# A change to a kernel

A Trainium2 kernel in Tile for eight cores. Each change is traced through the code before it is run; then its result is given, and at the end why.

## The inputs

From the reference program:

~~~python
kernel_name = 'mk_xattn_ffn_d1_seqx_r4_12f050'
~~~

The reference program's inputs, by name, type and shape, before any split over the cores:

~~~text
x: bfloat16 [8, 256, 512]
ctx_2048: bfloat16 [8, 256, 512]
L0_xattn_time_decay: bfloat16 [512]
L0_xattn_time_first: bfloat16 [512]
L0_ffn_gate_kernel: bfloat16 [512, 8]
L0_ffn_wi_0: bfloat16 [8, 512, 512]
L0_ffn_wi_1: bfloat16 [8, 512, 512]
L0_ffn_wo: bfloat16 [8, 512, 512]
~~~

## The kernel

This version passes the check below.

~~~python
import concourse.bass as bass
from concourse import mybir
from concourse.libnrt import PhysicalAddress, get_dma_mask_from_physical, logical_to_physical_core_id
from concourse.masks import make_identity
F32 = mybir.dt.float32
F16 = mybir.dt.float16
BF = mybir.dt.bfloat16
I32 = mybir.dt.int32
ALU = mybir.AluOpType
ACT = mybir.ActivationFunctionType
AX = mybir.AxisListType
ET = mybir.EngineType
EPS = 1e-5
T, C, E = 256, 512, 8
CH = 64
OC = 32
NOV = 12
NM = 8
SL = E * CH + NM * OC
def input_shard_spec():
    b = ("core_a", "core_b", "hbm")
    return {"x": (b, None, None), "ctx_2048": (b, None, None)}
def kernel(tc, ins, outs):
    nc = tc.nc
    x, ctx = ins["x"], ins["ctx_2048"]
    td, tf = ins["L0_xattn_time_decay"], ins["L0_xattn_time_first"]
    gate = ins["L0_ffn_gate_kernel"]
    wi0, wi1, wo = ins["L0_ffn_wi_0"], ins["L0_ffn_wi_1"], ins["L0_ffn_wo"]
    out = outs[0]
    V, S, G, PE = nc.vector, nc.scalar, nc.gpsimd, nc.tensor
    with (
        tc.sbuf_pool(name="c", bufs=1) as cp,
        tc.sbuf_pool(name="w", bufs=1) as wp,
        tc.psum_pool(name="acc", bufs=1) as acc,
        tc.psum_pool(name="ps", bufs=2) as ps,
    ):
        mine = [cp.tile([128, 256], BF, name=f"mine{q}") for q in range(4)]
        xs = cp.tile([128, 2, C], BF, name="xs")
        xn = cp.tile([128, 2, C], BF, name="xn")
        x1s = cp.tile([128, 2, C], F32, name="x1s")
        wi = [wp.tile([128, E, 4, 512], BF, name=f"wi{u}", offset=E * 4096 * u) for u in range(2)]
        wos = [wp.tile([128, E, 4, 256], BF, name=f"wos{h}", offset=E * 8192 + E * 2048 * h) for h in range(2)]
        idf = cp.tile([128, 128], F32, name="idf")
        idb = cp.tile([128, 128], BF, name="idb")
        one = cp.tile([128, 128], BF, name="one")
        tri = cp.tile([128, 128], BF, name="tri")
        io64 = cp.tile([128, CH, E], BF, name="io64")
        iov = cp.tile([128, NOV * OC], F16, name="iov")
        io7 = cp.tile([1, NOV, 1], F32, name="io7")
        one9 = cp.tile([128, E + 1], F32, name="one9")
        thr = cp.tile([128, 1, 6], F32, name="thr")
        nch = cp.tile([128, E + 1], F32, name="nch")
        mk = cp.tile([128, 2, E], BF, name="mk")
        cw = cp.tile([128, 2, E], BF, name="cw")
        def small(shape, name, dt=F32):
            return cp.tile(shape, dt, name=name)
        with tc.manual_schedule():
            with tc.sbuf_pool(name="k", bufs=1) as kp:
                S.preload_act_table_set("natural_log_exp_and_others")
                cs = kp.tile([128, 2, C], BF, name="cs")
                tds, tfs = kp.tile([128, 4], BF, name="tds"), kp.tile([128, 4], BF, name="tfs")
                gs = kp.tile([128, 4, E], BF, name="gs")
                nc.sync.dma_start(out=xs[:, 0, :], in_=x[0, 0:128, :])
                S.dma_start(out=xs[:, 1, :], in_=x[0, 128:256, :])
                nc.sync.dma_start(out=cs[:], in_=ctx[0].rearrange("(i p) c -> p i c", p=128))
                S.dma_start(out=tds[:], in_=td.rearrange("(p j) -> p j", j=4))
                S.dma_start(out=tfs[:], in_=tf.rearrange("(p j) -> p j", j=4))
                nc.sync.dma_start(out=gs[:], in_=gate.rearrange("(p j) e -> p j e", j=4))
                for u, w in enumerate((wi0, wi1)):
                    for e in range(E):
                        nc.sync.dma_start(out=wi[u][:, e], in_=w[e].rearrange("(p k) m -> p k m", k=4))
                for h in range(2):
                    for e in range(E):
                        nc.sync.dma_start(out=wos[h][:, e],
                                          in_=wo[e, :, 256 * h:256 * h + 256].rearrange("(p k) m -> p k m", k=4))
                epsc = cp.tile([128, 1], F32, name="epsc")
                V.memset(one[:], 1.0)
                V.memset(epsc[:], EPS)
                V.memset(one9[:], 1.0)
                V.memset(nch[:, 0:1], 0.0)
                for k in range(6):
                    G.memset(thr[:, :, k], CH + OC * k + 0.5)
                make_identity(nc, idf[:])
                G.memset(tri[:], 1.0)
                G.affine_select(out=tri[:], in_=tri[:], pattern=[[1, 128]], compare_op=ALU.is_ge, fill=0.0, base=0, channel_multiplier=-1)
                V.tensor_copy(idb[:], idf[:])
                aa = kp.tile([128, 4, T + 1], F32, name="aa")
                bb = kp.tile([128, 4, T + 1], F32, name="bb")
                G.memset(bb[:, :, 0], 1e-35)
                def warm(n):
                    wu = ps.tile([128, 4, 128], F32, name="h")
                    for _ in range(n):
                        PE.matmul(wu[:], one[:], one[:].unsqueeze(1).to_broadcast([128, 4, 128]), start=True, stop=True)
                warm(10)
                kn = kp.tile([128, 2, C], F32, name="kn")
                mv = kp.tile([128, 2, 2], F32, name="mv")
                lv = kp.tile([128, 2], F32, name="lv")
                rs = kp.tile([128, 2], F32, name="rs")
                st = kp.tile([128, 2, 6], F32, name="st")
                for i in range(2):
                    V.bn_stats(st[:, i, :], xs[:, i, :])
                    V.bn_aggr(mv[:, i, :], st[:, i, :])
                    S.activation(lv[:, i:i + 1], mv[:, i, 1:2], ACT.Ln, bias=epsc[:])
                    S.activation(rs[:, i:i + 1], lv[:, i:i + 1], ACT.Exp, scale=-0.5)
                for i in range(2):
                    V.tensor_scalar(kn[:, i, :], xs[:, i, :], mv[:, i, 0:1], rs[:, i:i + 1], ALU.subtract, ALU.mult)
                etd, ew = kp.tile([128, 4], F32, name="etd"), kp.tile([128, 4], F32, name="ew")
                tfc, eu = kp.tile([128, 4], F32, name="tfc"), kp.tile([128, 4], F32, name="eu")
                G.tensor_scalar(tfc[:], tfs[:], 64.0, None, ALU.min)
                S.activation(etd[:], tds[:], ACT.Exp)
                S.activation(eu[:], tfc[:], ACT.Exp)
                S.activation(ew[:], etd[:], ACT.Exp, scale=-1.0)
                deu = kp.tile([128, 4, 128], F32, name="deu")
                for j in range(4):
                    (V if j < 2 else G).tensor_scalar(deu[:, j, :], idf[:], eu[:, j:j + 1], None, ALU.mult)
                vT = kp.tile([128, 4, T], BF, name="vT")
                xT = kp.tile([128, 4, T], BF, name="xT")
                vps = ps.tile([128, 4, T], BF, name="y")
                for j in range(4):
                    for i in range(2):
                        PE.transpose(vps[:, j, 128 * i:128 * i + 128], cs[:, i, j::4], idb[:])
                S.copy(vT[:], vps[:])
                kT = [ps.tile([128, 2, T], F32, name="g") for _ in range(2)]
                for i in range(2):
                    for j in range(4):
                        PE.transpose(kT[j // 2][:, j % 2, 128 * i:128 * i + 128], kn[:, i, j::4], idf[:])
                gm = ps.tile([128, 1, E], F32, name="y")
                for j in range(4):
                    PE.matmul(gm[:, 0, :], one[:], gs[:, j, :], start=(j == 0), stop=(j == 3))
                gc = kp.tile([128, 4, E + 1], F32, name="gc")
                gch = kp.tile([128, 2, 4, E + 1], BF, name="gch")
                G.memset(gc[:, :, E:], -1.0 / C)
                G.memset(gch[:, 0, :, E:], -1.0 / C)
                G.memset(gch[:, 1, :, E:], 0.0)
                G.tensor_scalar(aa[:, :, 0], vT[:, :, 0], 1e-35, None, ALU.mult)
                nm = kp.tile([128, 4], F32, name="nm")
                ek = kp.tile([128, 4, T], F32, name="ek")
                ev = kp.tile([128, 4, T], F32, name="ev")
                yT = kp.tile([128, 4, T], F32, name="yT")
                yh = kp.tile([128, 4, T], BF, name="yh")
                yl = kp.tile([128, 4, T], BF, name="yl")
                ld = kp.tile([128, 4, T], F32, name="ld")
                num = kp.tile([128, 4, T], F32, name="num")
                for h in range(2):
                    V.tensor_reduce(nm[:, 2 * h:2 * h + 2], kT[h][:], AX.X, ALU.max, negate=True)
                    for j in (2 * h, 2 * h + 1):
                        S.activation(ek[:, j, :], kT[h][:, j % 2, :], ACT.Exp, bias=nm[:, j:j + 1])
                        G.tensor_tensor(ev[:, j, :], ek[:, j, :], vT[:, j, :], ALU.mult)
                xps = ps.tile([128, 4, T], BF, name="y")
                x1 = [acc.tile([128, C], F32, name=f"x1_{i}") for i in range(2)]
                def scan(dst, src, j):
                    V.tensor_tensor_scan(dst[:, j, 1:], ew[:, j:j + 1].to_broadcast([128, T]), src[:, j, :], 0.0, ALU.mult, ALU.add)
                def den(j):
                    d = ps.tile([128, T], F32, name="h")
                    PE.matmul(d[:], deu[:, j, :], ek[:, j, :], start=True, stop=False)
                    PE.matmul(d[:], idf[:], bb[:, j, :T], start=False, stop=True)
                    S.activation(ld[:, j, :], d[:], ACT.Ln)
                    S.activation(ld[:, j, :], ld[:, j, :], ACT.Exp, scale=-1.0)
                def fin(j):
                    V.scalar_tensor_tensor(num[:, j, :], ev[:, j, :], eu[:, j:j + 1], aa[:, j, :T], ALU.mult, ALU.add)
                    (V if j == 3 else G).tensor_tensor(yT[:, j, :], num[:, j, :], ld[:, j, :], ALU.mult)
                def split(j):
                    S.copy(yh[:, j, :], yT[:, j, :])
                    G.tensor_tensor(yl[:, j, :], yT[:, j, :], yh[:, j, :], ALU.subtract)
                for j in range(4):
                    for i in range(2):
                        PE.transpose(xps[:, j, 128 * i:128 * i + 128], xs[:, i, j::4], idb[:])
                S.copy(xT[:], xps[:])
                scan(bb, ek, 0)
                V.scalar_tensor_tensor(gc[:, :, :E], gm[:].to_broadcast([128, 4, E]), -1.0 / C, gs[:], ALU.mult, ALU.add)
                scan(bb, ek, 1)
                V.tensor_copy(gch[:, 0, :, :E], gc[:, :, :E])
                den(0)
                scan(aa, ev, 0)
                V.tensor_tensor(gch[:, 1, :, :E], gc[:, :, :E], gch[:, 0, :, :E], ALU.subtract)
                den(1)
                fin(0)
                scan(bb, ek, 2)
                split(0)
                den(2)
                scan(aa, ev, 1)
                fin(1)
                scan(bb, ek, 3)
                S.copy(yh[:, 1, :], yT[:, 1, :])
                den(3)
                scan(aa, ev, 2)
                G.tensor_tensor(yl[:, 1, :], yT[:, 1, :], yh[:, 1, :], ALU.subtract)
                fin(2)
                scan(aa, ev, 3)
                fin(3)
                for i in range(2):
                    PE.matmul(x1[i][:], idb[:], xs[:, i, :], start=True, stop=False)
                lg = [ps.tile([128, E + 1], F32, name="y") for _ in range(2)]
                def addy(j):
                    for i in range(2):
                        for k, yy in enumerate((yh, yl)):
                            PE.matmul(x1[i][:, j::4], yy[:, j, 128 * i:128 * i + 128], idb[:], start=False, stop=False)
                def lgy(j):
                    for i in range(2):
                        for k, (yy, h) in enumerate(((yh, 0), (yh, 1), (yl, 0))):
                            PE.matmul(lg[i][:], yy[:, j, 128 * i:128 * i + 128], gch[:, h, j, :], start=False, stop=False)
                for i in range(2):
                    for j in range(4):
                        for h in range(2):
                            PE.matmul(lg[i][:], xT[:, j, 128 * i:128 * i + 128], gch[:, h, j, :], start=(j == 0 and h == 0), stop=False)
                for j in range(2):
                    addy(j)
                    lgy(j)
                for j in (2, 3):
                    for i in range(2):
                        PE.matmul(lg[i][:], yT[:, j, 128 * i:128 * i + 128], gc[:, j, :], start=False, stop=(j == 3))
                for i in range(2):
                    for j in (2, 3):
                        PE.matmul(x1[i][:, j::4], yT[:, j, 128 * i:128 * i + 128], idf[:], start=False, stop=(j == 3))
                top = small([128, 2, 8], "top")
                for i in range(2):
                    V.max(top[:, i, :], lg[i][:, :E])
                for i in range(2):
                    V.tensor_scalar(mk[:, i, :], lg[i][:, :E], top[:, i, 1:2], None, ALU.is_ge)
                rt = ps.tile([128, 3, E], F32, name="g")
                PE.matmul(rt[:, 0, :], tri[:], mk[:, 0, :], start=True, stop=True)
                PE.matmul(rt[:, 1, :], one[:], mk[:, 0, :], start=True, stop=False)
                PE.matmul(rt[:, 1, :], tri[:], mk[:, 1, :], start=False, stop=True)
                PE.matmul(rt[:, 2, :], one[:], mk[:, 0, :], start=True, stop=False)
                PE.matmul(rt[:, 2, :], one[:], mk[:, 1, :], start=False, stop=True)
                mv2, lv2, rs2, nb2, nm2 = small([128, 2], "mv2"), small([128, 2], "lv2"), small([128, 2], "rs2"), small([128, 1], "nb2"), small([128, 1], "nm2")
                st2, ss = small([128, 6], "st2"), small([128, 1], "ss")
                sq = kp.tile([128, C], BF, name="sq")
                warm(8)
                S.copy(nm2[:], lg[1][:, E:])
                V.bn_stats(st2[:], x1[0][:])
                S.activation(sq[:], x1[1][:], ACT.Square, bias=nm2[:], accum_out=ss[:])
                V.bn_aggr(mv2[:], st2[:])
                S.activation(lv2[:, 1:], ss[:], ACT.Ln, bias=epsc[:], scale=1.0 / C)
                S.activation(rs2[:, 1:], lv2[:, 1:], ACT.Exp, scale=-0.5)
                S.activation(lv2[:, :1], mv2[:, 1:], ACT.Ln, bias=epsc[:])
                S.activation(rs2[:, :1], lv2[:, :1], ACT.Exp, scale=-0.5)
                S.activation(nb2[:], nm2[:], ACT.Copy, scale=rs2[:, 1:])
                G.iota(io64[:], pattern=[[1, CH], [0, E]], base=1, channel_multiplier=0, allow_small_or_imprecise_dtypes=True)
                G.iota(iov[:], pattern=[[1, NOV * OC]], base=1 + CH, channel_multiplier=0, allow_small_or_imprecise_dtypes=True)
                G.iota(io7[:, :, 0], pattern=[[1, NOV]], base=0, channel_multiplier=0, allow_small_or_imprecise_dtypes=True)
            with tc.sbuf_pool(name="m", bufs=1) as mp, tc.sbuf_pool(name="r", bufs=2) as rp:
                P = mp.tile([128, 2, SL], BF, name="P")
                Pw = mp.tile([128, 2, SL], BF, name="Pw")
                CT = mp.tile([128, 6, T], BF, name="CT")
                gT = mp.tile([128, E, 4, CH], BF, name="gT")
                pm = small([128, 2, E], "pm", BF)
                V.tensor_tensor(pm[:], rt[:, 0:2, :], mk[:], ALU.mult)
                cmp3 = small([128, E, 6], "cmp3")
                Pr = P[:, :, :E * CH].rearrange("p i (s e) -> p i s e", e=E)
                for i in range(2):
                    V.tensor_tensor(Pr[:, i], io64[:], pm[:, i, :].unsqueeze(1).to_broadcast([128, CH, E]), ALU.is_equal)
                S.activation(xn[:, 1, :], x1[1][:], ACT.Identity, bias=nb2[:], scale=rs2[:, 1:])
                V.tensor_scalar(xn[:, 0, :], x1[0][:], mv2[:, 0:1], rs2[:, :1], ALU.subtract, ALU.mult)
                nv = small([128, 2], "nv")
                V.scalar_tensor_tensor(nv[:], top[:, :, 0], -1.0, rs2[:], ALU.mult, ALU.mult)
                V.tensor_tensor(cmp3[:], rt[:, 2, :].unsqueeze(2).to_broadcast([128, E, 6]), thr[:].to_broadcast([128, E, 6]), ALU.is_gt)
                ee = small([128, 2, E], "ee")
                em = small([128, 2, E], "em")
                z, rz = small([128, 2], "z"), small([128, 2], "rz")
                def eexp(i):
                    S.activation(ee[:, i, :], lg[i][:, :E], ACT.Exp, bias=nv[:, i:i + 1], scale=rs2[:, i:i + 1])
                eexp(0)
                xg = {}
                def gather(b):
                    if b:
                        t = mp.tile([128, 4, 128], BF, name="xg", bufs=3)
                        xg[b] = [t[:, k, :] for k in range(4)]
                    else:
                        tt = [mp.tile([128, 2, 128], BF, name=f"xga{a}") for a in range(2)]
                        xg[b] = [tt[k // 2][:, k % 2, :] for k in range(4)]
                    if b:
                        g = ps.tile([128, 4, 128], F32, name="g")
                        gk = [g[:, k, :] for k in range(4)]
                    else:
                        g2 = [ps.tile([128, 2, 128], F32, name=n) for n in ("g", "h")]
                        gk = [g2[k // 2][:, k % 2, :] for k in range(4)]
                    for k in range(4):
                        for i in range(2):
                            m = Pr[:, i, :, 2 * b:2 * b + 2].rearrange("p s e -> p e s") if b < 4 else P[:, i, 128 * b:128 * b + 128]
                            PE.matmul(gk[k], xn[:, i, k::4], m, start=(i == 0), stop=(i == 1))
                    if b == 0:
                        V.tensor_copy(tt[0][:], g2[0][:])
                        S.copy(tt[1][:], g2[1][:])
                    elif b == 1:
                        V.tensor_copy(t[:], g[:])
                    else:
                        S.copy(t[:], g[:])
                inc = small([128, E + 1], "inc")
                t1, sv, tv = small([128, 2, E], "t1"), small([128, 2, E], "sv"), small([128, 2, 8], "tv")
                cmp_ = small([1, NOV, E], "cmp")
                eid, eidi = small([1, NOV], "eid"), small([1, NOV + 1], "eidi", I32)
                gather(0)
                eexp(1)
                dum = small([128, 2], "dum")
                S.activation(dum[:], ee[:, :, 0], ACT.Silu)
                V.tensor_reduce(nch[:, 1:], cmp3[:], AX.X, ALU.add)
                gather(1)
                V.tensor_tensor_scan(inc[:], one9[:], nch[:], 0.0, ALU.mult, ALU.add)
                V.tensor_tensor(cmp_[:], inc[0:1, 1:].unsqueeze(1).to_broadcast([1, NOV, E]), io7[:].to_broadcast([1, NOV, E]), ALU.is_le)
                V.scalar_tensor_tensor(t1[:], inc[:, :E].unsqueeze(1).to_broadcast([128, 2, E]), float(OC), pm[:], ALU.mult, ALU.add)
                V.tensor_reduce(eid[:], cmp_[:], AX.X, ALU.add)
                V.scalar_tensor_tensor(sv[:], pm[:], CH + 0.5, t1[:], ALU.is_gt, ALU.mult)
                V.tensor_scalar(eidi[:, :NOV], eid[:], float(E - 1), None, ALU.min)
                V.tensor_copy(eidi[:, NOV:], inc[0:1, E:])
                ld_ = dict(min_val=0, max_val=E - 1, skip_runtime_bounds_check_because="a count of at most 8, cut to 7")
                ldn = dict(min_val=0, max_val=NOV, skip_runtime_bounds_check_because="no routing needs more chunks")
                regs = nc.values_load_multi_w_load_instructions(eidi[0:1, :NM], engines=[ET.DVE, ET.Pool], **ld_)[1]
                for i in range(2):
                    V.max(tv[:, i, :], sv[:, i, :])
                def s1(c):
                    h = ps.tile([128, 2, 4, CH], F32, name="h")
                    xc = [t[:, CH * (c % 2):CH * (c % 2) + CH] for t in xg[c // 2]]
                    for u in range(2):
                        for m in range(4):
                            for k in range(4):
                                PE.matmul(h[:, u, m, :], wi[u][:, c, k, m::4], xc[k], start=(k == 0), stop=(k == 3))
                    s = rp.tile([128, 4, CH], BF, name="s")
                    S.activation(s[:], h[:, 0], ACT.Silu)
                    V.tensor_tensor(gT[:, c], h[:, 1], s[:], ALU.mult)
                pt = mp.tile([128, 2, 2, NM * OC], BF, name="pt")
                ws = small([128, 2, 2], "ws")
                wj = small([128, 2, 2, E], "wj")
                def pov(i):
                    for r in range(2):
                        V.tensor_scalar(pt[:, i, r, :], iov[:, :NM * OC], tv[:, i, r:r + 1], None, ALU.is_equal)
                    V.tensor_tensor(P[:, i, E * CH:], pt[:, i, 0, :], pt[:, i, 1, :], ALU.add)
                wq, woq = {}, {}
                def cpi(g, u, c, eng):
                    if (g, u) not in wq:
                        wq[g, u] = mp.tile([128, 4, 4, 512], BF, name="wq", bufs=NQ)
                    o, w = wq[g, u][:, c], wi[u][:, bass.ds(regs[4 * g + c], 1)].rearrange("p o k m -> p (o k) m")
                    (eng.copy if eng is S else eng.tensor_copy)(o, w)
                def cpo(g, h, c, eng):
                    if h not in woq:
                        woq[h] = mp.tile([128, 2, 4, 4, 256], BF, name="wq", bufs=NQ)
                    w = wos[h][:, bass.ds(regs[4 * g + c], 1)].rearrange("p o k m -> p (o k) m")
                    eng.tensor_copy(woq[h][:, g % 2, c], w)
                sg, gg, gD, tps = {}, {}, {}, {}
                def grp(g, xt):
                    hh = [ps.tile([128, 512], F32, name="h") for _ in range(2)]
                    for u in range(2):
                        for k in range(4):
                            for c in range(4):
                                PE.matmul(hh[u][32 * c:32 * c + 32, :], xt[k][:, 32 * c:32 * c + 32], wq[g, u][:, c, k, :], start=(k == 0), stop=(k == 3), tile_position=(0, 32 * c))
                    sg[g] = rp.tile([128, 512], BF, name="sg")
                    gg[g] = rp.tile([128, 512], BF, name="gg")
                    S.activation(sg[g][:], hh[0][:], ACT.Silu)
                    V.tensor_tensor(gg[g][:], hh[1][:], sg[g][:], ALU.mult)
                def grt(g):
                    tps[g] = ps.tile([128, 4, 128], BF, name="g")
                    for k in range(4):
                        PE.transpose(tps[g][:, k, :], gg[g][:, k::4], idb[:])
                    gD[g] = rp.tile([128, 4, 128], BF, name="gD")
                    S.copy(gD[g][:], tps[g][:])
                NQ = 4
                for a in ((0, 0, 2), (0, 0, 3), (1, 0, 2), (1, 0, 3), (0, 1, 3), (1, 1, 3)):
                    cpi(*a, G)
                s1(0)
                gather(2)
                V.tensor_tensor(em[:], ee[:], mk[:], ALU.mult)
                pov(0)
                s1(1)
                V.tensor_reduce(z[:], em[:], AX.X, ALU.add)
                pov(1)
                s1(2)
                cpi(0, 0, 0, V)
                V.reciprocal(rz[:], z[:])
                s1(3)
                gather(3)
                cpi(0, 0, 1, V)
                V.tensor_tensor(cw[:], em[:], rz[:].unsqueeze(2).to_broadcast([128, 2, E]), ALU.mult)
                V.tensor_tensor(wj[:, 0], sv[:, 0, :].unsqueeze(1).to_broadcast([128, 2, E]), tv[:, 0, 0:2].unsqueeze(2).to_broadcast([128, 2, E]), ALU.is_equal)
                s1(4)
                cpi(1, 0, 0, V)
                V.tensor_tensor(wj[:, 1], sv[:, 1, :].unsqueeze(1).to_broadcast([128, 2, E]), tv[:, 1, 0:2].unsqueeze(2).to_broadcast([128, 2, E]), ALU.is_equal)
                V.tensor_tensor(wj[:, 0], wj[:, 0], cw[:, 0, :].unsqueeze(1).to_broadcast([128, 2, E]), ALU.mult)
                s1(5)
                gather(4)
                gather(5)
                cpi(1, 0, 1, V)
                cpi(0, 1, 0, V)
                V.tensor_tensor(wj[:, 1], wj[:, 1], cw[:, 1, :].unsqueeze(1).to_broadcast([128, 2, E]), ALU.mult)
                s1(6)
                cpi(0, 1, 1, V)
                cpi(0, 1, 2, V)
                V.tensor_reduce(ws[:], wj[:], AX.X, ALU.add)
                s1(7)
                for i in range(2):
                    G.tensor_tensor(Pw[:, i, :E * CH].rearrange("p (s e) -> p s e", e=E), Pr[:, i], cw[:, i, :].unsqueeze(1).to_broadcast([128, CH, E]), ALU.mult)
                def pwo(dst, src, i):
                    for r in range(2):
                        S.activation(src[:, i, r, :], src[:, i, r, :], ACT.Copy, scale=ws[:, i, r:r + 1])
                    G.tensor_tensor(dst, src[:, i, 0, :], src[:, i, 1, :], ALU.add)
                def ctt(b0, n):
                    pp = ps.tile([128, n, T], BF, name="g")
                    for b in range(n):
                        for i in range(2):
                            if b0:
                                PE.transpose(pp[:, b, 128 * i:128 * i + 128], Pw[:, i, 128 * (b0 + b):128 * (b0 + b) + 128], idb[:])
                            else:
                                for a in range(2):
                                    PE.transpose(pp[64 * a:64 * a + 64, b, 128 * i:128 * i + 128], Pw[:, i, 2 * b + a:E * CH:E], idb[:], tile_position=(0, 64 * a))
                    S.copy(CT[:, b0:b0 + n], pp[:])
                ysb, fo = [None] * 2, [None] * 2
                def s2(h, q2):
                    y = ps.tile([128, 2, 256], F32, name="y")
                    for q in (2 * q2, 2 * q2 + 1):
                        for k in range(4):
                            for a in range(2):
                                c = 2 * q + a
                                PE.matmul(y[64 * a:64 * a + 64, q % 2, :], gT[:, c, k, :], wos[h][:, c, k, :], start=(k == 0), stop=(k == 3), tile_position=(0, 64 * a))
                    S.copy(ysb[h][:, 2 * q2:2 * q2 + 2, :], y[:])
                def s2d(h):
                    y = ps.tile([128, 2, 256], F32, name="y")
                    for g in range(2):
                        for k in range(4):
                            for c in range(4):
                                PE.matmul(y[32 * c:32 * c + 32, g, :], gD[g][:, k, 32 * c:32 * c + 32], woq[h][:, g, c, k, :], start=(k == 0), stop=(k == 3), tile_position=(0, 32 * c))
                    S.copy(ysb[h][:, 4:, :], y[:])
                def comb(h, qs, part=0, ii=(0, 1)):
                    if part != 2 and 1 in ii:
                        fo[h][1] = ps.tile([128, 256], F32, name="h")
                    for i in ii:
                        for n, q in enumerate(qs):
                            PE.matmul(fo[h][i][:], CT[:, q, 128 * i:128 * i + 128], ysb[h][:, q, :], start=(n == 0 and part != 2), stop=(n == len(qs) - 1 and part != 1))
                        if part != 1:
                            V.tensor_tensor(mine[2 * h + i][:], fo[h][i][:], x1s[:, i, 256 * h:256 * h + 256], ALU.add)
                for h in range(2):
                    ysb[h] = mp.tile([128, 6, 256], BF, name="ysb", bufs=2)
                for c in range(3):
                    cpi(1, 1, c, V)
                s2(0, 0)
                grp(0, xg[4])
                for i in range(2):
                    pwo(Pw[:, i, E * CH:], pt, i)
                grt(0)
                for c in range(4):
                    cpo(0, 0, c, V)
                for c in range(4):
                    cpo(1, 0, c, G if c == 3 else V)
                grp(1, xg[5])
                for i in range(2):
                    S.copy(x1s[:, i, :], x1[i][:])
                for h in range(2):
                    fo[h] = [acc.tile([128, 256], F32, name=f"x1_{h}"), None]
                s2(0, 1)
                grt(1)
                ctt(0, 4)
                ctt(4, 2)
                s2d(0)
                for g in range(2):
                    for c in range(4):
                        cpo(g, 1, c, G if c == 3 else V)
                s2(1, 0)
                comb(0, range(6))
                s2d(1)
                s2(1, 1)
                comb(1, (0, 1, 4, 5), 1, (0,))
                comb(1, (2, 3), 2, (0,))
                comb(1, range(6), 0, (1,))
        every = [wp.tile([128, 8, 256], BF, name=f"every{q}", offset=4096 * q) for q in range(4)]
        with tc.collective(replica_groups=[list(range(8))], shared_outs=[e[:] for e in every], sems=4) as cc:
            for arm in tc.SwitchCoreId([ET.Pool], n=128):
                base = arm.logical - arm.logical % 8
                rank = arm.logical % 8
                dst = logical_to_physical_core_id(base, arm.node_id_4, trn_type="TRN2")
                pa = PhysicalAddress.from_phys(dst)
                mask = get_dma_mask_from_physical(arm.pa.phys, dst)
                if rank:
                    for q in range(4):
                        cc.remote_dma(every[q][:, rank], mine[q][:], remote_sem=cc.sems[q], pid=pa.pnc, routing_id=pa.rid, dma_engine_mask=mask)
                else:
                    cc.wait_entry_barrier(synchronizes=[every[0][:]])
                    for q in range(4):
                        total = sum(
                            get_dma_mask_from_physical(logical_to_physical_core_id(base + r, arm.node_id_4, trn_type="TRN2"), dst).bit_count()
                            for r in range(1, 8)
                        )
                        cc.wait_inc(cc.sems[q], total, acquire=[every[q][:]])
        pid = nc.sync.partition_id()
        with tc.If(pid == 0):
            for q in range(4):
                h, i = q // 2, q % 2
                o = out[:, 128 * i:128 * i + 128, 256 * h:256 * h + 256]
                nc.sync.dma_start(out=o[0], in_=mine[q][:])
                nc.sync.dma_start(out=o[1:].rearrange("b p f -> p b f"), in_=every[q][:, 1:, :])
~~~

## The check

Each version is built for the chip and then run in the instruction-level simulator with its race detector on. The run must end, and the outputs must be finite and agree with the reference within bounds. A version can fail by a data race, a semaphore race, a deadlock, NaN or inf, wrong values, a read of memory that it has not written, or a refusal by the build. The simulator fills memory that was never written with NaN and refuses most reads of bytes that still belong to an earlier tile. Tile gives a tile its slot at its first write; tiles of one tag take their slots in the order in which the code first writes them, while other ready work may be reordered; a deadlock over slots is found when the kernel is built.

## Change 1, to the kernel above

~~~diff
--- before.py
+++ after.py
@@ -426,6 +426,42 @@
                             PE.matmul(fo[h][i][:], CT[:, q, 128 * i:128 * i + 128], ysb[h][:, q, :], start=(n == 0 and part != 2), stop=(n == len(qs) - 1 and part != 1))
                         if part != 1:
                             V.tensor_tensor(mine[2 * h + i][:], fo[h][i][:], x1s[:, i, 256 * h:256 * h + 256], ALU.add)
+                def more():
+                    o = NM * OC
+                    for i in range(2):
+                        for r in range(2):
+                            V.tensor_scalar(pt[:, i, r, :128], iov[:, o:], tv[:, i, r:r + 1], None, ALU.is_equal)
+                        V.tensor_tensor(P[:, i, SL - 128:], pt[:, i, 0, :128], pt[:, i, 1, :128], ALU.add)
+                        for r in range(2):
+                            V.tensor_scalar(pt[:, i, r, :128], pt[:, i, r, :128], ws[:, i, r:r + 1], None, ALU.mult)
+                        V.tensor_tensor(Pw[:, i, SL - 128:], pt[:, i, 0, :128], pt[:, i, 1, :128], ALU.add)
+                    r2 = nc.values_load_multi_w_load_instructions(eidi[0:1, NM:NOV], engines=[ET.DVE], **ld_)[1]
+                    for u in range(2):
+                        wq[2, u] = mp.tile([128, 4, 4, 512], BF, name="wq", bufs=NQ)
+                        for c in range(4):
+                            V.tensor_copy(wq[2, u][:, c], wi[u][:, bass.ds(r2[c], 1)].rearrange("p o k m -> p (o k) m"))
+                    gather(5)
+                    grp(2, xg[5])
+                    grt(2)
+                    w2 = mp.tile([128, 2, 4, 4, 256], BF, name="wq", bufs=NQ)
+                    for h in range(2):
+                        for c in range(4):
+                            V.tensor_copy(w2[:, h, c], wos[h][:, bass.ds(r2[c], 1)].rearrange("p o k m -> p (o k) m"))
+                    y2, c2 = rp.tile([128, 512], BF, name="sg"), rp.tile([128, 512], BF, name="gg")
+                    y = ps.tile([128, 2, 256], F32, name="y")
+                    for h in range(2):
+                        for k in range(4):
+                            for c in range(4):
+                                PE.matmul(y[32 * c:32 * c + 32, h, :], gD[2][:, k, 32 * c:32 * c + 32], w2[:, h, c, k, :], start=(k == 0), stop=(k == 3), tile_position=(0, 32 * c))
+                    S.copy(y2[:], y[:].rearrange("p h d -> p (h d)"))
+                    pp = ps.tile([128, T], BF, name="g")
+                    for i in range(2):
+                        PE.transpose(pp[:, 128 * i:128 * i + 128], Pw[:, i, SL - 128:], idb[:])
+                    S.copy(c2[:, :T], pp[:])
+                    for i in range(2):
+                        f = ps.tile([128, 512], F32, name="g")
+                        PE.matmul(f[:], c2[:, 128 * i:128 * i + 128], y2[:], start=True, stop=True)
+                        V.tensor_tensor(x1s[:, i, :], f[:], x1s[:, i, :], ALU.add)
                 for h in range(2):
                     ysb[h] = mp.tile([128, 6, 256], BF, name="ysb", bufs=2)
                 for c in range(3):
@@ -434,6 +470,7 @@
                 grp(0, xg[4])
                 for i in range(2):
                     pwo(Pw[:, i, E * CH:], pt, i)
+                s2(0, 1)
                 grt(0)
                 for c in range(4):
                     cpo(0, 0, c, V)
@@ -444,7 +481,6 @@
                     S.copy(x1s[:, i, :], x1[i][:])
                 for h in range(2):
                     fo[h] = [acc.tile([128, 256], F32, name=f"x1_{h}"), None]
-                s2(0, 1)
                 grt(1)
                 ctt(0, 4)
                 ctt(4, 2)
@@ -453,6 +489,9 @@
                     for c in range(4):
                         cpo(g, 1, c, G if c == 3 else V)
                 s2(1, 0)
+                nov = nc.values_load_multi_w_load_instructions(eidi[0:1, NOV:], engines=[ET.PE, ET.Activation, ET.DVE], **ldn)[1][0]
+                with tc.If(nov > NM):
+                    more()
                 comb(0, range(6))
                 s2d(1)
                 s2(1, 1)
~~~

### Trace

1. Hunks in order.
   - Hunk 1 defines `more()`. It touches `pt`, the last 128 columns of `P` and `Pw`, `iov[:, 256:]`, `eidi[0:1, 8:12]`, tag `wq` (three more tiles), `xg` (one more), `sg`/`gg` (two more each), `gD` (one more), PSUM tags `g`, `h`, `y`, and `x1s`.
   - Hunks 2 and 3 move `s2(0, 1)` from after `grp(1, xg[5])` and the `x1s` copies to between `pwo` and `grt(0)`.
   - Hunk 4 loads `nov` from `eidi[0:1, NOV:]` on PE, Activation and DVE, then runs `more()` under `tc.If(nov > NM)`, between `s2(1, 0)` and `comb(0, range(6))`.

2. Moved `s2(0, 1)`. It reads `gT[:, c]` for c = 4..7, all written by `s1(7)` at the latest, and `wos[0]`, loaded by DMA. It writes a `y` tile of 2*256*4 = 2048 bytes, one bank, and copies it to `ysb[0][:, 2:4, :]`. The `y` tag has two slots; `s2(0, 0)` holds one until its own `S.copy`, which comes earlier. The next `y` user is `s2d(0)`. Nothing between needs its result before it is issued. The move is harmless.

3. Indices and values in `more()`. `SL = 8*64 + 8*32 = 768`, so `SL - 128:` is 640:768, the same columns `gather(5)` reads as `128 * b:128 * b + 128`. `iov` has 12*32 = 384 columns from value 65; `iov[:, 256:]` is 128 columns holding 321..448, exact in fp16. `sv` is `32*inc + pm`, with pm ≥ 65 for an overflow, so chunks 8..11 map to exactly these values. `eidi` is 13 wide; `eidi[:, :NOV]` and `eidi[:, NOV:]` are both written by V before. `ws` is reduced before `s2(0, 0)`. Every name read has a writer.

4. Is overwriting `P`, `pt`, `Pw` at that place safe? `P[:, i, 640:]` was last read by the first `gather(5)`. `pt` was last read by `pwo`. `Pw[:, i, 640:]` was last read by `ctt(4, 2)`, issued before the branch. These are the same tiles, so Tile records the write-after-read dependences. The contribution is added to `x1s`, which `comb` reads afterwards, so the arithmetic placement is also right.

5. Tag `wq`, `NQ = 4`. First writes: (0,0) slot 0, (1,0) slot 1, (0,1) slot 2, (1,1) slot 3, then `woq[0]` slot 0 and `woq[1]` slot 2, both after `grp(0)`. In `more()`: `wq[2,0]` and `wq[2,1]` need two slots: of the tiles (1,0), (0,1) and (1,1) the last reader is `grp(1, xg[5])`, before the branch. `w2` needs a further slot: `woq[0]`'s last reader is `s2d(0)`, before the branch. `woq[1]` is still live for `s2d(1)`, but its slot is not needed. Sizes agree: 4*4*512 = 2*4*4*256 = 8192 elements. This tag closes.

6. Tag `xg`, `bufs=3`. b = 1, 2, 3 take slots 0, 1, 2; b = 4 and 5 take 0 and 1 after `s1(3)` and `s1(5)`. The sixth tile wants slot 2, of `xg[3]`, last read by `s1(7)`. That is earlier, so it is free.

7. Tags `sg` and `gg`, pool `rp`, `bufs=2`. `sg[0]` is read by the V multiply in `grp(0)`, `gg[0]` by the transposes of `grt(0)`; group 1 likewise. All finish before the branch. `sg[2]`/`gg[2]` take slot 0 and `y2`/`c2` take slot 1. Both are the same [128, 512] BF shape. No trouble.

8. Tag `gD`, also pool `rp`, `bufs=2`. Who still reads the two earlier tiles? `grt(0)` first-writes `gD[0]` (slot 0) and `grt(1)` first-writes `gD[1]` (slot 1). `s2d(h)` reads both: `for g in range(2)` ... `gD[g][:, k, 32 * c:32 * c + 32]`. It is called twice: `s2d(0)` before the branch, and `s2d(1)` after it, following `comb(0, range(6))`. So at the branch, both slots are live until the last matmul of `s2d(1)`.

9. Inside the branch `grt(2)` runs `gD[g] = rp.tile([128, 4, 128], BF, name="gD")` with g = 2, a third tile of this tag, first written by `S.copy(gD[g][:], tps[g][:])`. That write needs a slot released by every accessor of `gD[0]` or `gD[1]`. `s2d(1)`'s matmuls come later than the branch in the code, and both blocks lie under `tc.manual_schedule()`.

10. Could the scheduler move `s2d(1)` ahead? An `If` is scheduled as one unit that does not interleave with outside instructions, and the branch body holds PE work, including the `gD[2]` matmuls. `s2d(1)` would have to be hoisted before the whole branch. Tile's tiles of a tag keep code order of first write, but other ready work may be reordered where scheduling is free. Here the enclosing manual schedule keeps the code's order. The body waits for a release that lies behind it: the cycle is copy of `gD[2]` → release of a `gD` slot → `s2d(1)` → end of the branch → that copy. The runtime value of `nov` does not matter, since slots are assigned at build.

11. Remaining PSUM places. `y` and `h` tiles inside the branch: those before it are copied out before, and `fo[0][1]`, `fo[1][1]` are first written after. Tag `g` gets the `gather`, `tps`, `pp`, and two `f` tiles, each one bank at most and released in turn. Bank count stays 2 + 6 = 8.

12. Operand legality and engines. The branch body uses V, PE and S only: `gather(5)` copies with S. `nov` is loaded on exactly those three engines and `r2` on DVE, the only engine that uses it. GpSimd touches no PSUM there, as the Trainium skill's PSUM page demands. Each matmul output is at most 512 fp32 columns. No operand fault appears.

13. Weighing. Numbers, indices, `wq`, `xg`, `sg`, `gg` and PSUM all close. The fault is the third `gD` tile in a two-slot tag while both earlier tiles await `s2d(1)` after the branch. It is met when the kernel is built, on every routing, so the forecast is a slot deadlock.

Verdict before the run: it deadlocks (chance of passing: 5 in 100).

### Result

The version deadlocked.

~~~text
concourse.bass_interp.DeadlockException: Deadlock detected!
Tile every0_1357 (needed by I-1362, InstRemoteDMABroadcastHostgenTriggerAnt from kernel.py::502) is waiting for a slot of tag 'offset=0 bytes=4096 bufs=1 align_bytes=32' of pool 'w' (bufs=1); live tiles on the bytes of that tag's free slots: wi0_113.
Tile every1_1358 (needed by I-1362, InstRemoteDMABroadcastHostgenTriggerAnt from kernel.py::502) is waiting for a slot of tag 'offset=4096 bytes=4096 bufs=1 align_bytes=32' of pool 'w' (bufs=1); live tiles on the bytes of that tag's free slots: wi0_113.
Tile every2_1359 (needed by I-1362, InstRemoteDMABroadcastHostgenTriggerAnt from kernel.py::502) is waiting for a slot of tag 'offset=8192 bytes=4096 bufs=1 align_bytes=32' of pool 'w' (bufs=1); live tiles on the bytes of that tag's free slots: wi0_113.
Tile every3_1360 (needed by I-1362, InstRemoteDMABroadcastHostgenTriggerAnt from kernel.py::502) is waiting for a slot of tag 'offset=12288 bytes=4096 bufs=1 align_bytes=32' of pool 'w' (bufs=1); live tiles on the bytes of that tag's free slots: wi0_113.
Tile gD_1215 (needed by I-1129, BassTileConditionalBlock from kernel.py::493) is waiting for a slot of tag 'gD' (without tag= or offset=, a tile's tag is its name) of pool 'r' (bufs=2); all of that tag's slots are held by gD_1037, gD_979.
If the tiles on a line above must be live at the same time, raise bufs= for their tag or give some of them another tag.
If tiles on the same bytes must be live at the same time, give one of them other bytes, for example with offset= or a larger ring window.
Core 0, ins I-1273, InstMatmult from kernel.py::426 deadlocked waiting for instruction I-1129, BassTileConditionalBlock from kernel.py::493 to start in instruction I-1273
Core 0, ins I-1274, InstMatmult from kernel.py::426 deadlocked waiting for instruction I-1273, InstMatmult from kernel.py::426 to start in instruction I-1274
[cut]
~~~

## Trying a fix

Steps 8 to 10 found this fault. The waiting gD_1215 is the tile of grt(2), and gD_1037 and gD_979 are those of grt(0) and grt(1), held for s2d(1). The conditional block is I-1129; the matmuls at line 426 and the every0 to every3 tiles over wi0_113 queue behind it. Issuing s2d(1) before the branch frees both gD slots.

~~~diff
--- before.py
+++ after.py
@@ -490,9 +490,9 @@
                         cpo(g, 1, c, G if c == 3 else V)
                 s2(1, 0)
+                s2d(1)
                 nov = nc.values_load_multi_w_load_instructions(eidi[0:1, NOV:], engines=[ET.PE, ET.Activation, ET.DVE], **ldn)[1][0]
                 with tc.If(nov > NM):
                     more()
                 comb(0, range(6))
-                s2d(1)
                 s2(1, 1)
                 comb(1, (0, 1, 4, 5), 1, (0,))
~~~

All inputs of s2d(1) are ready before the branch: gD of both groups, woq[1] from the preceding cpo calls, and ysb[1]. Its y tile is copied out at once, so the two y slots still suffice, and woq[1] frees a fourth wq slot. No byte is added to SBUF or PSUM. The remaining risk is a second fault inside the branch, such as its register loads or a race, which the deadlock hid; none appears on reading. Chance of passing: 85 in 100.

The patched version passed the check.

The patch cures the fault: with `s2d(1)` ahead of the branch the version builds and agrees with the reference, although it was not run on a chip. All of change 1 stays. The patch gives up the place of `s2d(1)` behind `more()` and `comb(0, range(6))`, so the branch now follows its matmuls and copy. The run does not show how often the branch was taken. No other place needs mending. One word of the try is off: `ysb[1]` is the tile that `s2d(1)` writes, not an input of it.

## Why change 1 failed

A tile needs a slot whose holder has no accessor left, and an `If` is scheduled as one unit, so a reader that the schedule keeps behind the block cannot free a slot for a tile inside it. The rule comes from the message, which names the slots' holders and the waiting block, and from the code order. Before the change only two groups existed, so `gD` had two tiles for two slots and never had to reuse one.

On a chip. The build stops while the instructions are being ordered, so no program exists and nothing reaches a chip.

The trace in hindsight. The forecast was right. Steps 8 and 9 decided it, and step 10 added the block that cannot interleave.

Step 5 has a slip that changes nothing: of the tiles (0,1) and (1,1) it says the last reader is `grp(1, xg[5])`, but `wq[0, 1]` is read only by `grp(0, xg[4])`. Both groups stand before the branch, so its conclusion on `wq` stands. In the patched version `woq[1]` is finished before the branch as well.

The message supports step 10 on whether `s2d(1)` could be hoisted: a `comb` matmul that the code places ahead of `s2d(1)` waits for the block to start. Step 10 took that from the builder's ordering, not from a printed line. The trace did not foresee the secondary `every` lines.

To carry over. When a block inserted under manual scheduling calls a helper that allocates a tile, count that tag's slots and check that enough of them are free at the block: an earlier tile whose last access stands after the block keeps its slot.
